# A change to a kernel

A Trainium2 kernel in raw Bass. Each change is traced through the code before it is run; then its result is given, and at the end why.

## The inputs

From the reference program:

~~~python
kernel_name = 'mk_decoder_preln_d1_seqx_r8_4acd30'
~~~

The reference program's inputs, by name, type and shape:

~~~text
x: float32 [32, 56, 256]
ctx_2048: float32 [32, 1500, 256]
mask_BxS2_ik0: int32 [32, 1500]
L0_attn_gamma: float32 [256]
L0_attn_Wq: float32 [256, 2048]
L0_attn_Wkv: float32 [256, 256]
L0_attn_Wo: float32 [2048, 256]
L0_xattn_Wq: float32 [256, 256]
L0_xattn_bq: float32 [256]
L0_xattn_Wk: float32 [256, 256]
L0_xattn_bk: float32 [256]
L0_xattn_Wv: float32 [256, 256]
L0_xattn_bv: float32 [256]
L0_xattn_Wo: float32 [256, 256]
L0_xattn_bo: float32 [256]
L0_xattn_ln_gamma: float32 [256]
L0_xattn_ln_beta: float32 [256]
L0_xattn_residual_scale: float32 []
L0_ffn_gate_w: float32 [1024, 256]
L0_ffn_gate_b: float32 [1024]
L0_ffn_val_w: float32 [1024, 256]
L0_ffn_val_b: float32 [1024]
L0_ffn_out_w: float32 [256, 1024]
L0_ffn_out_b: float32 [256]
~~~

## The kernel

This version passes the check below. Parts that the changes do not touch are left out, as marked.

~~~python
from contextlib import ExitStack
import numpy as np
import concourse.bass as bass
from concourse import mybir
from concourse.alu_op_type import AluOpType as ALU
F32 = mybir.dt.float32
F32R = mybir.dt.float32r
BF16 = mybir.dt.bfloat16
I32 = mybir.dt.int32
ACT = mybir.ActivationFunctionType
X = mybir.AxisListType.X
P = 128
BATCH, S, D = 32, 56, 256
T_CTX = 1500
DC = D // P
ROWS = 2 * S
PAIRS = BATCH // 2
AH, DH = 16, 128
XH, HD = 16, 16
HG, HJ = 4, 4
HR, HE = 4, 2
HID = 4 * D
EPS = 1e-5
GROUP = 4
GROUPS = BATCH // GROUP
GP = GROUP // 2
GR = GROUP * S
AU = AH // 2
SP = 64
RING = 3
TOTALS = (4, 8, 12)
N_EARLY = 8
N_LATE = 6
WEIGHTS_AT = 13
TILE = 125
CHUNK = 500
CT = CHUNK // TILE
BC = T_CTX // CHUNK
BT = T_CTX // TILE
PC = 2 * BC
PT = 2 * BT
# ... lines 42 to 49 stand in the diff
VW = 2 * HD
ROUND = 12582912.0
LIMIT_LO, LIMIT_HI = float(np.exp(-50.0)), float(np.exp(50.0))
def wait_apart(eng, sem, value, open_sem):
    if not isinstance(value, int):
        value = eng.to_reg(value)
    eng.wait_ge(open_sem, 1)
    eng.wait_ge(sem, value)
class Chain:
    def __init__(self, eng, sem, base=0):
        self.eng, self.sem, self.base, self.n = eng, sem, base, 0
    def inc(self, ins):
        self.n += 1
        ins.then_inc(self.sem, 1)
    def value(self):
        return self.base + self.n
    def wait(self):
        self.eng.wait_ge(self.sem, self.value())
    def __call__(self, ins):
        self.inc(ins)
        self.wait()
def block_a(nc, dram, keep, early):
    rows, queries, gate_q, val_q, out_q, w_scale = keep
    w_raw = early.raw
    ctx = ExitStack()
    with ctx:
        def sb(name, shape, dt=F32):
            return ctx.enter_context(nc.sbuf_tensor(name, shape, dt))
        def sem(name):
            return ctx.enter_context(nc.semaphore(name))
        w_q = sb("w_q", [P, DC, AH * DH])
        early.share(w_q[:, :, :].rearrange("p c n -> p (c n)"))
        w_kv = sb("w_kv", [P, DC, 2 * DH])
        w_oh = sb("w_oh", [P, AH, D], F32R)
        w_ol = sb("w_ol", [P, AH, D], F32R)
        w_xq = sb("w_xq", [P, DC, D])
        b_xq = sb("b_xq", [P, DC])
        gamma = sb("gamma", [P, DC])
        cos = sb("cos", [P, S])
        sin = sb("sin", [P, S])
        causal = sb("causal", [P, S])
        ident = sb("ident_a", [P, P])
        ones = sb("ones_a", [P, P])
        w_sum = sb("w_sum", [P, 3])
        w_inv = sb("w_inv", [P, 3])
        stats = sb("stats", [ROWS, PAIRS, 6])
        moments = sb("moments", [ROWS, PAIRS, 2])
# ... lines 97 to 175 left out
        half = AU // 2
        units = [("norm", 0), ("kv", 0)] + [("q", 0, u) for u in range(half)] + [("norm", 1)]
        units += [("q", 0, u) for u in range(half, AU)] + [("kv", 1)]
        for p in range(PAIRS):
            g, j = divmod(p, GP)
# ... lines 181 to 187 left out
            if p in TOTALS:
                units += [("total", TOTALS.index(p))]
# ... lines 190 to 220 left out
        def _(sp):
# ... lines 222 to 232 left out
            for first, last, raw in O_PARTS:
                sp.dma_start(raw.rearrange("p (h n) -> p h n", n=D),
                             dram["attn_Wo"].rearrange("(h p) n -> p h n", p=P)[:, first:last, :]).then_inc(wo_in, 16)
# ... lines 236 to 259 left out
        def _(pool):
# ... lines 261 to 301 left out
            for u in range(AU):
                sines(("q", 0, u))
                if u == half - 1:
                    power1(2)
            sines(("kv", 1))
            for p in range(PAIRS):
                g, j = divmod(p, GP)
# ... lines 309 to 329 left out
        def _(dve):
            chain = Chain(dve, step_a)
            def norm_stats(first, last):
                for p in range(first, last):
                    chain.inc(nc.vector.bn_stats(stats[:, p, :], rows[:, p, :]))
                chain.wait()
                for p in range(first, last):
                    chain.inc(nc.vector.bn_aggr(moments[:, p, :], stats[:, p, :]))
                chain.wait()
                nc.vector.tensor_scalar(var_eps[:, first:last], moments[:, first:last, 1], 1.0 + EPS, EPS * EPS,
# ... lines 340 to 413 left out
            def quantise(n, part):
# ... lines 415 to 418 left out
                elif part == 1:
# ... lines 420 to 426 left out
                elif part == 2:
# ... lines 428 to 440 left out
            for u in range(1, half):
# ... lines 442 to 445 left out
            for u in range(half, AU):
# ... lines 447 to 450 left out
            for p in range(PAIRS):
                g, j = divmod(p, GP)
# ... lines 453 to 489 left out
        def _(act):
# ... lines 491 to 512 left out
            def exps(p):
# ... lines 514 to 550 left out
            for u in range(AU):
                if u == half:
# ... lines 553 to 556 left out
            for p in range(PAIRS):
                g, j = divmod(p, GP)
# ... lines 559 to 563 left out
                exps(p)
                if p == PAIRS - 1:
                    early.split_high(nc, act, early_w_in, early_w_high, early_ctx_in[0], early_high)
# ... lines 567 to 590 left out
        def _(pe):
# ... lines 592 to 628 left out
            def scores(p):
                g, j = divmod(p, GP)
                wait_rotated(pe, ROT[("kv", g)])
                if p:
                    pe.wait_ge(scores_read, p)
                for u in range(AU):
                    wait_rotated(pe, ROT[("q", g, u)])
                    for b in range(2):
                        for h in range(2):
                            ins = nc.tensor.matmul(score_ps[SP * h:SP * h + SP, b, u * S:(u + 1) * S],
                                                   qT[g % 2][:, u, 2 * j + b, h, :], keyT[g % 2][:, 2 * j + b, :],
                                                   start=True, stop=True, skip_group_check=True)
                ins.then_inc(scores_done, 1)
# ... lines 642 to 650 left out
            def out_heads(p, k):
                g, j = divmod(p, GP)
# ... lines 653 to 661 left out
            def out_rows(p):
# ... lines 663 to 665 left out
                if p < PLAIN:
                    for first, last, raw in O_PARTS:
                        for h in range(first, last):
                            ins = nc.tensor.matmul(to[0:ROWS, 0:D], out_plain(h // AU)[:, h % AU, :],
                                                   raw[:, D * (h - first):D * (h - first + 1)], start=(h == 0),
# ... lines 671 to 711 left out
            for u in range(AU):
                if u == half:
# ... lines 714 to 718 left out
            for p in range(PAIRS):
                g, j = divmod(p, GP)
                more = [AU // 2 * j + k for k in range(AU // 2)] if g + 1 < GROUPS else []
                scores(p)
# ... lines 723 to 730 left out
                if p in TOTALS:
                    total(TOTALS.index(p))
# ... lines 733 to 771 left out
class Early:
    def __init__(self, sb):
# ... lines 774 to 782 left out
        self.top = sb("top", [TILE, BATCH, BT])
# ... lines 784 to 788 left out
    def share(self, room):
        n = 2 * DC * D
        self.w_f = room[:, 0:n].rearrange("p (k c n) -> p k c n", k=2, c=DC)
        self.mask_i = room[0:TILE, n:n + BATCH * BT].bitcast(I32).rearrange("p (b t) -> p b t", b=BATCH)
# ... lines 793 to 803 left out
    def split_high(self, nc, act, w_in, w_high, ctx_in, high_ready):
        act.wait_ge(w_in, 32)
        for k in range(2):
            nc.scalar.copy(self.w_h[:, k, :, :], self.w_f[:, k, :, :]).then_inc(w_high, 1)
        act.wait_ge(ctx_in, 16)
        for k in range(DC):
            nc.scalar.copy(self.high[:, k, :], self.ring(0)[:, k, :]).then_inc(high_ready, 1)
    def split_low(self, nc, pool, high_ready):
        for k in range(DC):
            pool.wait_ge(high_ready, k + 1)
            nc.gpsimd.tensor_tensor(self.low[:, k, :], self.ring(0)[:, k, :], self.high[:, k, :].bitcast(F32), ALU.subtract)
    def spread_queries(self, nc, pool, queries):
        for n in range(2):
            for k in range(DC):
                nc.gpsimd.tensor_tensor(
                    self.spread[n][:, k, :, :],
                    queries[:, k, n * S:(n + 1) * S].unsqueeze(1).to_broadcast([P, HE, S]),
                    self.head_of[:, :].unsqueeze(2).to_broadcast([P, HE, S]), ALU.mult)
    def set_up(self, nc, dve, chain, w_high, loaded):
        dve.wait_ge(w_high, 2)
        for k in range(2):
            nc.vector.tensor_tensor(self.w_l[:, k, :, :], self.w_f[:, k, :, :],
                                    self.w_h[:, k, :, :].bitcast(F32), ALU.subtract)
        dve.wait_ge(loaded, 16 * N_EARLY)
        chain(nc.vector.tensor_scalar(self.top[:, :, :], self.mask_i, 0.5, LIMIT_HI, ALU.is_gt, ALU.mult))
        chain.inc(nc.vector.tensor_scalar(self.top[:, :, :], self.top[:, :, :], LIMIT_LO, None, ALU.add))
        chain(nc.vector.tensor_scalar(self.res[:, :], self.res[:, :], 0.0, 0.3, ALU.max, ALU.min))
        chain.inc(nc.vector.tensor_scalar(self.b_xo[:, :], self.b_xo[:, :], self.res[:, 0:1], None, ALU.mult))
def block_b(nc, dram, out, keep, early):
    rows, queries, gate_q, val_q, out_q, w_scale = keep
    ctx = ExitStack()
    with ctx:
        def sb(name, shape, dt=F32):
            return ctx.enter_context(nc.sbuf_tensor(name, shape, dt))
        def sem(name):
            return ctx.enter_context(nc.semaphore(name))
        raw = [early.ring(0), early.ring(1), sb("raw2", [P, DC, CHUNK])]
        high = [early.high, sb("high1", [P, DC, CHUNK], F32R)]
        low = [early.low, sb("low1", [P, DC, CHUNK], F32R)]
        w_h, w_l, b_k, spread, top = early.w_h, early.w_l, early.b_k, early.spread, early.top
        head_of, ident_h, b_v, b_xo, res, part = early.head_of, early.ident_h, early.b_v, early.b_xo, early.res, early.part
        w_xo = sb("w_xo", [P, HG // 2, D])
        ln_gamma = sb("ln_gamma", [ROWS, D])
        ln_beta = sb("ln_beta", [ROWS, D])
        gate_b = sb("gate_b", [ROWS, HID])
        val_b = sb("val_b", [ROWS, HID])
# ... lines 850 to 856 stand in the diff
        delta = sb("delta", [ROWS, D])
        x3 = sb("x3", [ROWS, D])
        x3_bias = sb("x3_bias", [ROWS, D])
        z3 = sb("z3", [ROWS, D])
        stats = sb("stats_b", [ROWS, 6])
        moments = sb("moments_b", [ROWS, 2])
        var_eps = sb("var_eps_b", [ROWS, 1])
        rstd = sb("rstd_b", [ROWS, 1])
        minus_half = sb("minus_half_b", [ROWS, 1])
        amax = sb("amax", [ROWS, 2])
        spread3 = sb("spread3", [ROWS, 1])
        quant = sb("quant", [ROWS, 2])
        dequant = sb("dequant", [ROWS, 3])
        xq = sb("xq", [ROWS, D], BF16)
        xqT = sb("xqT", [P, DC, ROWS], BF16)
        gate = sb("gate", [ROWS, HID])
        sig = sb("sig", [ROWS, HID])
        hidden = sb("hidden", [ROWS, HID])
        hq = sb("hq", [ROWS, HID], BF16)
        hqT = sb("hqT", [P, HID // P, ROWS], BF16)
        y_out = sb("y_out", [ROWS, D])
        score_ps = ctx.enter_context(nc.psum_tensor("score_ps", [P, HR, 512], F32))
        proj_ps = [ctx.enter_context(nc.psum_tensor(f"proj_ps{n}", [P, 512], F32)) for n in range(2)]
        sum_ps = ctx.enter_context(nc.psum_tensor("sum_ps", [P, HG, S], F32))
        side_ps = ctx.enter_context(nc.psum_tensor("side_ps", [P, 512], F32))
        ctx_in = [sem(f"ctx_in{n}") for n in range(3)]
        late_in = sem("late_in")
        setup_p = sem("setup_p")
        high_ready = sem("high_ready")
        low_ready = sem("low_ready")
        piece_ready = sem("piece_ready")
        keys_ready = sem("keys_ready")
        vals_ready = sem("vals_ready")
        spread_ready = sem("spread_ready")
        scores_ready = sem("scores_ready")
        exps_ready = sem("exps_ready")
        probs_ready = sem("probs_ready")
        probs_used = sem("probs_used")
        sums_read = sem("sums_read")
        tail_step = sem("tail_step")
        div_step = sem("div_step")
        side_ready = sem("side_ready")
        side_read = sem("side_read")
        heads_ready = sem("heads_ready")
        var_ready = sem("var_ready_b")
        rstd_ready = sem("rstd_ready_b")
# ... lines 903 to 911 left out
        LAST = PAIRS - 1
# ... lines 913 to 917 left out
        def up_ps(p, n):
            return score_ps[0:ROWS, n - 2, :] if p == LAST else side_ps[0:ROWS, :]
        block = ctx.enter_context(nc.Block())
        @block.sync
        def _(sp):
# ... lines 923 to 937 left out
            def body(i, first, last):
                for c in range(PC):
                    if last and c >= 3:
                        break
                    if PC * i + c:
                        sp.wait_ge(low_ready, DC * (PC * i + c))
                    load(c % 3, 2 * i + 1 + c // BC, c)
                if not first:
                    store(i - 1)
            body(0, True, False)
            for i in range(1, LAST):
                body(i, False, False)
            body(LAST, False, True)
            store(LAST)
            sp.wait_ge(out_stored, 16 * PAIRS)
        @block.gpsimd
        def _(pool):
# ... lines 955 to 968 left out
                        queries[:, k, n * S:(n + 1) * S].unsqueeze(1).to_broadcast([P, HE, S]),
                        head_of[:, :].unsqueeze(2).to_broadcast([P, HE, S]), ALU.mult).then_inc(spread_ready, 1)
            def add_beta(p):
                if p == 0:
                    pool.wait_ge(late_in, 16 * N_LATE)
                nc.gpsimd.tensor_tensor(rows[:, p, :], rows[:, p, :], ln_beta[:, :], ALU.add).then_inc(rows_ready, 1)
            def add_bias(p):
                pool.wait_ge(x3_ready, p + 1)
                nc.gpsimd.tensor_tensor(x3_bias[:, :], x3[:, :], out_b[:, :], ALU.add).then_inc(bias_ready, 1)
            def power(n):
                pool.wait_ge(var_ready, n + 1)
                nc.gpsimd.tensor_tensor(rstd[:, :], var_eps[:, :], minus_half[:, :], ALU.pow).then_inc(rstd_ready, 1)
            def body(i, first, last):
                for c in range(PC):
                    if not (last and c >= PC - 2):
                        pool.wait_ge(piece_ready, 4 * (PC * i + c + 1))
                        split_low(PC * i + c + 2, (c + 2) % 3, 2 * i + (c + 2) // 3 + 1, c % 2)
                    if c == 0 and not first:
                        pool.wait_ge(scores_ready, NT * i)
                        spread_queries(2 * i + 1, 1)
                    if c == 1 and not first:
                        power(2 * (i - 1))
                        power(2 * (i - 1) + 1)
                        add_bias(i - 1)
                    if c == 3:
                        add_beta(i)
                    if c == 3 and not last:
                        pool.wait_ge(scores_ready, NT * i + BN)
                        spread_queries(2 * i + 2, 0)
            split_low(1, 1, 1, 1)
            body(0, True, False)
            for i in range(1, LAST):
                body(i, False, False)
            body(LAST, False, True)
            power(2 * LAST)
            power(2 * LAST + 1)
            add_bias(LAST)
        @block.scalar
        def _(act):
            def split_high(ring, load_n, r, k):
                wait_chunk(act, ring, load_n)
                nc.scalar.copy(high[r][:, k, :], raw[ring][:, k, :]).then_inc(high_ready, 1)
            def keys_out(x, p, r):
                act.wait_ge(piece_ready, 4 * x + p + 1)
                nc.scalar.activation(keys[r][:, p, :], proj_ps[p][:, 0:CHUNK], ACT.Identity,
                                     bias=b_k[:, p:p + 1]).then_inc(keys_ready, 1)
# ... lines 1015 to 1022 stand in the diff
                act.wait_ge(gate_ready, 2 * p + k + 1)
# ... lines 1024 to 1041 stand in the diff
                keys_out(0, p, 0)
            body(0, True, False)
            for i in range(1, LAST):
                body(i, False, False)
            body(LAST, False, True)
            for k in range(2):
                gate_tanh(LAST, k)
        @block.vector
        def _(dve):
            def values_copy(x, q, r):
                dve.wait_ge(piece_ready, 4 * x + q + 3)
                nc.vector.tensor_copy(vals[r][:, 2 * q:2 * q + 2, :, 0:HD],
                                      proj_ps[q][0:TILE, :].rearrange("p (k h d) -> p k h d", k=2, d=HD))\
# ... lines 1055 to 1061 stand in the diff
            def read_sums(i, k):
                even, odd = sum_ps[:, 0::2, :], sum_ps[:, 1::2, :]
                chain = Chain(dve, div_step, DIVS * (2 * i + k))
                dve.wait_ge(probs_used, NT * i + BN * (k + 1))
                chain.inc(nc.vector.tensor_scalar(totals[:, k, :, :], odd, part[:, 0:1], None, ALU.mult))
                chain(nc.vector.tensor_scalar(sums[:, k, :, :], odd, part[:, 1:2], None, ALU.mult))
                chain.inc(nc.vector.scalar_tensor_tensor(totals[:, k, :, :], even, part[:, 1:2], totals[:, k, :, :],
                                                         ALU.mult, ALU.add))
                chain(nc.vector.scalar_tensor_tensor(sums[:, k, :, :], even, part[:, 0:1], sums[:, k, :, :],
                                                     ALU.mult, ALU.add))
                nc.vector.sem_inc(sums_read, 1)
                assert chain.n == READS
            def divide(p, k):
                chain = Chain(dve, div_step, DIVS * (2 * p + k) + READS)
                chain(nc.vector.stream_shuffle(totals[:, k, :, :].rearrange("p a s -> p (a s)"),
                                               totals[:, k, :, :].rearrange("p a s -> p (a s)"), SWAP))
                chain(nc.vector.reciprocal(totals[:, k, :, :], totals[:, k, :, :]))
                chain(nc.vector.tensor_tensor(sums[:, k, :, :], sums[:, k, :, :], totals[:, k, :, :], ALU.mult))
                assert READS + chain.n == DIVS
                nc.vector.tensor_tensor(heads[:, :, k, :], sums[:, k, :, :],
                                        b_v[:, :].unsqueeze(2).to_broadcast([P, HG // 2, S]), ALU.add)\
                  .then_inc(heads_ready, 1)
            def side(p, n):
                dve.wait_ge(side_ready, SIDES * p + n + 1)
            def tail_steps(p, first):
                chain = Chain(dve, tail_step, TAIL * p)
                def moments_of(src):
                    chain.inc(nc.vector.bn_stats(stats[:, :], src))
                    chain.wait()
                    chain(nc.vector.bn_aggr(moments[:, :], stats[:, :]))
                    nc.vector.tensor_scalar(var_eps[:, :], moments[:, 1:2], EPS, None, ALU.add).then_inc(var_ready, 1)
                def project():
                    side(p, 0)
                    nc.vector.scalar_tensor_tensor(delta[:, :], side_ps[0:ROWS, 0:D], res[:, 0:1], b_xo[:, :],
                                                   ALU.mult, ALU.add).then_inc(side_read, 1)
                    dve.wait_ge(side_read, SIDES * p + 1)
                    moments_of(delta[:, :])
                def add_delta():
                    chain(nc.vector.scalar_tensor_tensor(delta[:, :], delta[:, :], moments[:, 0:1], ln_gamma[:, :],
                                                         ALU.subtract, ALU.mult))
                    dve.wait_ge(rstd_ready, 2 * p + 1)
                    dve.wait_ge(rows_ready, p + 1)
                    nc.vector.scalar_tensor_tensor(x3[:, :], delta[:, :], rstd[:, 0:1], rows[:, p, :],
                                                   ALU.mult, ALU.add).then_inc(x3_ready, 1)
                    dve.wait_ge(x3_ready, p + 1)
                    moments_of(x3[:, :])
                    chain(nc.vector.tensor_scalar(z3[:, :], x3[:, :], moments[:, 0:1], None, ALU.subtract))
# ... lines 1109 to 1122 left out
                def quantise_hidden():
                    chain(nc.vector.tensor_reduce(amax[:, 1:2], hidden[:, :], X, ALU.max, apply_absolute_value=True))
                    chain(nc.vector.tensor_scalar(amax[:, 1:2], amax[:, 1:2], 1e-5, 1.0 / 127.0, ALU.max, ALU.mult))
                    chain(nc.vector.reciprocal(quant[:, 1:2], amax[:, 1:2]))
                    quantise(1, hidden[:, :], hq[:, :])
                    chain.inc(nc.vector.tensor_scalar(dequant[:, 2:3], amax[:, 1:2], w_scale[0:ROWS, 2:3], None, ALU.mult))
                def rows_turned():
                    side(p, 1)
                    nc.vector.tensor_copy(xqT[:, :, :].rearrange("p c n -> p (c n)"),
                                          side_ps[:, 0:ROWS].bitcast(BF16)).then_inc(side_read, 1)
                def gates(k):
                    side(p, 2 + k)
                    chain.wait()
                    nc.vector.scalar_tensor_tensor(gate[:, 512 * k:512 * k + 512], up_ps(p, 2 + k), dequant[:, 0:1],
                                                   gate_b[:, 512 * k:512 * k + 512], ALU.mult, ALU.add)\
                      .then_inc(gate_ready, 1)
                    dve.wait_ge(gate_ready, 2 * p + k + 1)
                    nc.vector.sem_inc(side_read, 1)
                def values_(k):
                    side(p, 4 + k)
                    chain.inc(nc.vector.scalar_tensor_tensor(
                        hidden[:, 512 * k:512 * k + 512], up_ps(p, 4 + k), dequant[:, 1:2],
                        val_b[:, 512 * k:512 * k + 512], ALU.mult, ALU.add))
                    chain.wait()
                    nc.vector.sem_inc(side_read, 1)
                def silu(k):
                    h = slice(512 * k, 512 * k + 512)
                    dve.wait_ge(sig_ready, 2 * p + k + 1)
                    chain(nc.vector.scalar_tensor_tensor(sig[:, h], sig[:, h], 1.0, gate[:, h], ALU.add, ALU.mult))
                    chain(nc.vector.scalar_tensor_tensor(hidden[:, h], sig[:, h], 0.5, hidden[:, h], ALU.mult, ALU.mult))
                def hidden_turned():
                    side(p, 6)
                    nc.vector.tensor_copy(hqT[:, :, :].rearrange("p c n -> p (c n)"),
                                          side_ps[:, 0:HID // P * ROWS // 2].bitcast(BF16)).then_inc(side_read, 1)
                def finish():
                    side(p, 7)
                    chain.wait()
                    if not first:
                        dve.wait_ge(out_stored, 16 * p)
                    dve.wait_ge(bias_ready, p + 1)
                    nc.vector.scalar_tensor_tensor(y_out[:, :], side_ps[0:ROWS, 0:D], dequant[:, 2:3], x3_bias[:, :],
                                                   ALU.mult, ALU.add).then_inc(out_ready, 1)
                    dve.wait_ge(out_ready, p + 1)
                    nc.vector.sem_inc(side_read, 1)
                    assert chain.n == TAIL
                return {0: lambda: divide(p, 0), 1: lambda: divide(p, 1), 2: project, 3: add_delta, 4: quantise_rows,
# ... lines 1169 to 1198 stand in the diff
                values_copy(0, q, 0)
            body(0, True, False)
            dve.wait_ge(late_in, 16 * N_LATE)
# ... lines 1202 to 1209 stand in the diff
                    step()
        @block.tensor
        def _(pe):
            def piece(x, p, r, cold=False):
                if p == 0 and x:
                    pe.wait_ge(low_ready, DC * x)
                if p >= 2:
                    pe.wait_ge(keys_ready, 2 * x + p - 1)
                elif not cold:
                    pe.wait_ge(vals_ready, 2 * x + p - 1)
                if p < 2:
                    terms = [(w_h, high), (w_h, low), (w_l, high)]
                    for n, (w, part) in enumerate(terms):
                        for k in range(DC):
                            ins = nc.tensor.matmul(proj_ps[p][:, 0:CHUNK], w[:, 0, k, p * P:(p + 1) * P],
                                                   part[r][:, k, :], start=(n == 0 and k == 0),
                                                   stop=(n == 2 and k == DC - 1))
                else:
                    terms = [(high, w_h), (high, w_l), (low, w_h)]
                    for q in range(2):
                        at = (2 * (p - 2) + q) * TILE
                        for n, (part, w) in enumerate(terms):
                            for k in range(DC):
                                ins = nc.tensor.matmul(proj_ps[p - 2][0:TILE, q * D:(q + 1) * D],
                                                       part[r][:, k, at:at + TILE], w[:, 1, k, :],
                                                       start=(n == 0 and k == 0), stop=(n == 2 and k == DC - 1))
                ins.then_inc(piece_ready, 1)
            def scores(i, t, warm):
                c, at = t // 2, 2 * (t % 2)
                if t % 2 == 0:
                    pe.wait_ge(keys_ready, 2 * (PC * i + c) + 2)
                if t % BN == 0 and i:
                    pe.wait_ge(spread_ready, DC * (2 * i + t // BN - 1))
                if warm:
                    pe.wait_ge(exps_ready, NT * i + t)
                for half in range(2):
                    for k in range(DC):
                        for r in range(HR):
                            to = half * QW + k * HE * S
                            ins = nc.tensor.matmul(
                                score_ps[0:TILE, r, to:to + HE * S],
                                keys[c % 2][32 * r:32 * r + 32, k, (at + half) * TILE:(at + half + 1) * TILE],
                                spread[t // BN][32 * r:32 * r + 32, k, :, :].rearrange("p e s -> p (e s)"),
                                start=True, stop=True)
                ins.then_inc(scores_ready, 1)
            def value_and_ones(r, tile, head):
                at = (tile * XH + head) * VW - (HD if head // HJ % 2 else 0)
                return vals[r][:, :, :, :].rearrange("p t h v -> p (t h v)")[:, at:at + VW]
            def add_up(i, t, warm):
                c, at = t // 2, 2 * (t % 2)
                b = t // BN
                pe.wait_ge(vals_ready, 2 * (PC * i + c) + t % 2 + 1)
                if t % BN == 0 and warm:
                    pe.wait_ge(sums_read, 2 * i + b)
                for half in range(2):
                    pe.wait_ge(probs_ready, 2 * (NT * i + t) + half + 1)
                    for g in range(HG):
                        for h in range(HJ):
                            k, r, e = (HJ * g + h) // (HR * HE), (HJ * g + h) // HE % HR, h % HE
# ... lines 1269 to 1275 stand in the diff
            def side(p, n, ready, value):
                if n:
                    pe.wait_ge(side_read, SIDES * p + n)
                pe.wait_ge(ready, value)
            def tail_steps(p):
                def project():
                    side(p, 0, heads_ready, 2 * p + 2)
                    for a in range(HG // 2):
                        ins = nc.tensor.matmul(side_ps[0:ROWS, 0:D], heads[:, a, :, :].rearrange("p k s -> p (k s)"),
                                               w_xo[:, a, :], start=(a == 0), stop=(a == HG // 2 - 1))
                    ins.then_inc(side_ready, 1)
                def turn_rows():
                    side(p, 1, xq_ready, p + 1)
                    for c in range(DC):
                        ins = nc.tensor.transpose(side_ps[:, c * ROWS // 2:(c + 1) * ROWS // 2].bitcast(BF16),
                                                  xq[:, c * P:(c + 1) * P], ident_h[0:ROWS, 0:ROWS])
                    ins.then_inc(side_ready, 1)
                def up(n, w, k):
                    if p == LAST:
                        pe.wait_ge(exps_ready, NT * PAIRS)
                        pe.wait_ge(side_read, SIDES * p + 2)
                    else:
                        side(p, n, side_read, SIDES * p + 2)
                    for c in range(DC):
                        ins = nc.tensor.matmul(up_ps(p, n), xqT[:, c, :], w[:, c, 512 * k:512 * k + 512],
                                               start=(c == 0), stop=(c == DC - 1))
                    ins.then_inc(side_ready, 1)
                def turn_hidden():
                    side(p, 6, hq_ready, p + 1)
                    for c in range(HID // P):
                        ins = nc.tensor.transpose(side_ps[:, c * ROWS // 2:(c + 1) * ROWS // 2].bitcast(BF16),
                                                  hq[:, c * P:(c + 1) * P], ident_h[0:ROWS, 0:ROWS])
                    ins.then_inc(side_ready, 1)
                def down():
                    side(p, 7, side_read, SIDES * p + 7)
                    for c in range(HID // P):
                        ins = nc.tensor.matmul(side_ps[0:ROWS, 0:D], hqT[:, c, :], out_q[:, c, :],
                                               start=(c == 0), stop=(c == HID // P - 1))
                    ins.then_inc(side_ready, 1)
                return {2: project, 5: turn_rows, 6: lambda: up(2, gate_q, 0), 7: lambda: up(3, gate_q, 1),
                        8: lambda: up(4, val_q, 0), 9: lambda: up(5, val_q, 1), 11: turn_hidden, 12: down}
            def spare(n):
# ... lines 1318 to 1342 stand in the diff
            body(0, True, False)
            pe.wait_ge(late_in, 16 * N_LATE)
            for i in range(1, LAST):
                body(i, False, False)
            body(LAST, False, True)
            spare(6)
            add_up(LAST, NT - 1, True)
            steps = tail_steps(LAST)
            spare(14)
            steps[2]()
            spare(22)
            steps[5]()
            spare(1)
            for t in range(6, 10):
                steps[t]()
            spare(33)
            steps[11]()
            spare(3)
            steps[12]()
def build(nc, dram, out):
    ctx = ExitStack()
    with ctx:
        def sb(name, shape, dt=F32):
            return ctx.enter_context(nc.sbuf_tensor(name, shape, dt))
        keep = (sb("rows", [ROWS, PAIRS, D]), sb("queries", [P, DC, BATCH * S]), sb("gate_q", [P, DC, HID], BF16),
                sb("val_q", [P, DC, HID], BF16), sb("out_q", [P, HID // P, D], BF16), sb("w_scale", [P, 3]))
        early = Early(sb)
        block_a(nc, dram, keep, early)
        block_b(nc, dram, out, keep, early)
def constants():
    inv_freq = (1.0 / np.float32(10000.0) ** (np.arange(0, DH, 2, dtype=np.float32) / np.float32(DH))).astype(np.float32)
    angle = np.arange(S, dtype=np.float32)[:, None] * inv_freq[None, :]
    cos, sin = np.cos(angle).astype(np.float32).T, np.sin(angle).astype(np.float32).T
    row = np.arange(P)
    pos = np.arange(P) % SP
    return {
        "c_ident": np.eye(P, dtype=np.float32),
        "c_ident_h": np.eye(P, dtype=mybir.dt.np(BF16)),
        "c_cos": np.concatenate([cos, cos], 0),
        "c_sin": np.concatenate([-sin, sin], 0),
        "c_causal": np.where(np.arange(S)[None, :] > pos[:, None], np.float32(-3e38), np.float32(0)).astype(np.float32),
        "c_part": np.stack([row % (2 * HD) < HD, row % (2 * HD) >= HD], 1).astype(np.float32),
        "c_head_of": (row[:, None] // HD % HE == np.arange(HE)[None, :]).astype(np.float32),
    }
def kernel(x, ctx_2048, mask_BxS2_ik0, L0_attn_gamma, L0_attn_Wq, L0_attn_Wkv, L0_attn_Wo, L0_xattn_Wq, L0_xattn_bq,
           L0_xattn_Wk, L0_xattn_bk, L0_xattn_Wv, L0_xattn_bv, L0_xattn_Wo, L0_xattn_bo, L0_xattn_ln_gamma,
           L0_xattn_ln_beta, L0_xattn_residual_scale, L0_ffn_gate_w, L0_ffn_gate_b, L0_ffn_val_w, L0_ffn_val_b,
# ... lines 1390 to 1393 left out
    arrays = {
        "x": a(x).reshape(BATCH * S, D),
        "ctxT": a(ctx_2048).transpose(0, 2, 1),
        "mask": a(mask_BxS2_ik0).reshape(BATCH, BT, TILE).transpose(2, 0, 1),
# ... lines 1398 to 1415 left out
~~~

## The check

Each version is built for the chip and then run in the instruction-level simulator with its race detector on. The run must end, and the outputs must be finite and agree with the reference within bounds. A version can fail by a data race, a semaphore race, a deadlock, NaN or inf, wrong values, a read of memory that it has not written, or a refusal by the build. The simulator fills memory that was never written with NaN and refuses most reads of bytes that still belong to an earlier tile. The race detector takes semaphore waits and drains, with what follows from them, as order. Queue order serves between TensorE's matmuls and transposes, except in the row-tile case below; on another engine it does not order a compute instruction's write after an earlier compute instruction's read, whatever the distance. It also counts as data races, when nothing orders them, two engines on one PSUM bank and 32-partition quadrant, reads included; two matmuls from different row tiles of one tiling mode into one bank and quadrant; and two Pool instructions in which different Q7 cores both read or both write the same 16 partitions, the cores being counted from each operand's start partition. A wait on an engine's compute instruction covers its earlier compute instructions. Most reads of SBUF or PSUM bytes last written under another tensor's name are refused, padding included.

## Change 1, to the kernel above

~~~diff
--- before.py
+++ after.py
@@ -42,8 +42,8 @@
 QW = DC * HE * S
 NT = PT // 2
 BN = BT // 2
-GATES = (7, 8)
-AFTER = (2, 5)
+TWINS = NT // 2
+SLOTS = 3
 SWAP = [(n + HD) % (2 * HD) for n in range(2 * HD)]
 READS = 4
 DIVS = 7
@@ -850,7 +850,7 @@
         out_b = sb("out_b", [ROWS, D])
         keys = [sb(f"keys{n}", [P, DC, CHUNK]) for n in range(2)]
         vals = [sb(f"vals{n}", [TILE, CT, XH, VW]) for n in range(2)]
-        exps = [sb(f"exps{n}", [TILE, 2, HR, QW]) for n in range(2)]
+        exps = [sb(f"exps{n}", [TILE, 2, HR, QW]) for n in range(SLOTS)]
         sums = sb("sums_b", [P, 2, HG // 2, S])
         totals = sb("totals", [P, 2, HG // 2, S])
         heads = sb("heads", [P, HG // 2, 2, S])
@@ -1015,8 +1015,8 @@
             def exp_twin(i, t, warm):
                 act.wait_ge(scores_ready, NT * i + t + 1)
                 if warm:
-                    act.wait_ge(probs_used, NT * i + t - 1)
-                nc.scalar.activation(exps[t % 2][:, :, :, :].rearrange("p h r n -> p r h n"),
+                    act.wait_ge(probs_used, NT * i + t - SLOTS + 1)
+                nc.scalar.activation(exps[t % SLOTS][:, :, :, :].rearrange("p h r n -> p r h n"),
                                      score_ps[0:TILE, :, 0:2 * QW].rearrange("p r (h n) -> p r h n", h=2),
                                      ACT.Exp, scale=0.25).then_inc(exps_ready, 1)
             def gate_tanh(p, k):
@@ -1024,18 +1024,19 @@
                 nc.scalar.activation(sig[:, 512 * k:512 * k + 512], gate[:, 512 * k:512 * k + 512], ACT.Tanh,
                                      scale=0.5).then_inc(sig_ready, 1)
             def body(i, first, last):
-                for t in range(NT):
-                    c, half = divmod(t, 2)
-                    x = PC * i + c
-                    exp_twin(i, t, not first or t >= 2)
-                    if half == 0:
-                        for p in range(DC):
-                            if not (last and c == PC - 1):
-                                keys_out(x + 1, p, (c + 1) % 2)
-                            if not (last and c >= PC - 2):
-                                split_high((c + 2) % 3, 2 * i + (c + 2) // 3 + 1, c % 2, p)
-                    if not first and t in GATES:
-                        gate_tanh(i - 1, GATES.index(t))
+                for m in range(TWINS):
+                    x = PC * i + m
+                    exp_twin(i, 2 * m, not first or 2 * m >= SLOTS)
+                    if not first and m == 4:
+                        gate_tanh(i - 1, 1)
+                    exp_twin(i, 2 * m + 1, not first or 2 * m + 1 >= SLOTS)
+                    for p in range(DC):
+                        if not (last and m == PC - 1):
+                            keys_out(x + 1, p, (m + 1) % 2)
+                        if not (last and m >= PC - 2):
+                            split_high((m + 2) % 3, 2 * i + (m + 2) // 3 + 1, m % 2, p)
+                    if not first and m == 3:
+                        gate_tanh(i - 1, 0)
             for k in range(DC):
                 split_high(1, 1, 1, k)
             for p in range(2):
@@ -1055,7 +1056,7 @@
                   .then_inc(vals_ready, 1)
             def limit(i, t, half):
                 dve.wait_ge(exps_ready, NT * i + t + 1)
-                tile = exps[t % 2][:, half, :, :].rearrange("p r n -> p (r n)")
+                tile = exps[t % SLOTS][:, half, :, :].rearrange("p r n -> p (r n)")
                 n, at = 2 * i + t // BN, 2 * (t % BN) + half
                 nc.vector.tensor_scalar(tile, tile, LIMIT_LO, top[:, n, at:at + 1], ALU.max, ALU.min)\
                   .then_inc(probs_ready, 1)
@@ -1169,30 +1170,30 @@
                         5: rows_turned, 6: lambda: gates(0), 7: lambda: gates(1), 8: lambda: (values_(0), silu(0)),
                         9: lambda: (values_(1), silu(1)), 10: quantise_hidden,
                         11: hidden_turned, 12: finish}
+            HIDDEN = 10
             TAIL = 2 + 1 + 2 + 2 + 3 + 1 + 2 + 2 + 4 + 3 + 1 + 1
             def body(i, first, last):
                 tail = {} if first else tail_steps(i - 1, False)
-                for t in range(NT):
-                    c, half = divmod(t, 2)
+                for m in range(TWINS):
+                    e, o = 2 * m, 2 * m + 1
+                    if e == HIDDEN and e in tail:
+                        tail[e]()
                     for k in range(2):
-                        if t:
-                            limit(i, t - 1, k)
-                        elif not first:
-                            limit(i - 1, NT - 1, k)
-                    if t == 1 and not first:
+                        limit(i, e, k)
+                    if e == 0 and not first:
                         read_sums(i - 1, 1)
-                    if t == BN + 1:
+                    if e == BN:
                         read_sums(i, 0)
-                    if t in tail and t not in AFTER:
-                        tail[t]()
-                    if last and t == BN + 3:
+                    if e in tail and e != HIDDEN:
+                        tail[e]()
+                    for k in range(2):
+                        limit(i, o, k)
+                    if o in tail:
+                        tail[o]()
+                    if last and o == BN + 3:
                         divide(i, 0)
-                    for q in range(2) if half == 1 and not (last and c == PC - 1) else ():
-                        if q == 1 and t in tail and t in AFTER:
-                            tail[t]()
-                        values_copy(PC * i + c + 1, q, (c + 1) % 2)
-                    if half == 0 and t in tail and t in AFTER:
-                        tail[t]()
+                    for q in range(2) if not (last and m == PC - 1) else ():
+                        values_copy(PC * i + m + 1, q, (m + 1) % 2)
                 if not first:
                     tail[NT]()
             for q in range(2):
@@ -1202,8 +1203,6 @@
             for i in range(1, LAST):
                 body(i, False, False)
             body(LAST, False, True)
-            for half in range(2):
-                limit(LAST, NT - 1, half)
             read_sums(LAST, 1)
             for t, step in tail_steps(LAST, False).items():
                 if t:
@@ -1269,7 +1268,7 @@
                             col = (k * HE + e) * S
                             ins = nc.tensor.matmul(
                                 sum_ps[32 * h:32 * h + VW, g, :], value_and_ones(c % 2, at + half, HJ * g + h),
-                                exps[t % 2][:, half, r, col:col + S],
+                                exps[t % SLOTS][:, half, r, col:col + S],
                                 start=(t % BN == 0 and half == 0 and g == 0),
                                 stop=(t % BN == BN - 1 and half == 1), skip_group_check=True)
                 ins.then_inc(probs_used, 1)
@@ -1318,25 +1317,35 @@
                 keep_clock(nc, early.idle, proj_ps[0][:, :], n)
             def body(i, first, last):
                 tail = {} if first else tail_steps(i - 1)
-                for t in range(NT):
-                    c, half = divmod(t, 2)
-                    scores(i, t, not first or t >= 1)
-                    if t in tail and t not in AFTER:
-                        tail[t]()
-                    if not (last and c == PC - 1):
-                        for p in (2 * half, 2 * half + 1):
-                            piece(PC * i + c + 1, p, (c + 1) % 2)
-                    if t in tail and t in AFTER:
-                        tail[t]()
-                    if last and c == PC - 1:
+                for m in range(TWINS):
+                    e, o = 2 * m, 2 * m + 1
+                    x, r = PC * i + m + 1, (m + 1) % 2
+                    scores(i, e, not first or e >= 1)
+                    for n in (e - 2, e - 1):
+                        if n >= 0:
+                            add_up(i, n, not first or n >= BN)
+                        elif not first:
+                            add_up(i - 1, NT + n, True)
+                    if first and m == 0:
+                        piece(x, 0, r)
+                        piece(x, 1, r)
+                    scores(i, o, True)
+                    if e in tail:
+                        tail[e]()
+                    if not (first and m == 0) and not (last and m == PC - 1):
+                        piece(x, 0, r)
+                        piece(x, 1, r)
+                    if o in tail:
+                        tail[o]()
+                    if not (last and m == PC - 1):
+                        piece(x, 2, r)
+                        piece(x, 3, r)
+                    else:
                         pe.wait_ge(vals_ready, 2 * PC * PAIRS)
                         spare(3)
-                    if t == NT - 1 and not first:
+                        add_up(i, e, True)
+                    if o == NT - 1 and not first:
                         tail[NT]()
-                    if t:
-                        add_up(i, t - 1, not first or t - 1 >= BN)
-                    elif not first:
-                        add_up(i - 1, NT - 1, True)
             for p in range(4):
                 piece(0, p, 0, cold=True)
             pe.wait_ge(setup_p, 3)
~~~

### Trace

1. The hunks in order:
 - Constants: `GATES` and `AFTER` go; `TWINS = NT // 2` and `SLOTS = 3` come.
 - `exps`: two SBUF slots become three.
 - `exp_twin`: the slot becomes `t % SLOTS`, and the `probs_used` wait becomes `NT*i + t - SLOTS + 1`.
 - Scalar `body`: tiles go in pairs; `keys_out` and `split_high` follow the odd tile; the `gate_tanh` calls move.
 - `limit` and `add_up`: slot index only.
 - Vector `body`: `limit` of the current tiles instead of the previous one; `read_sums`, `tail`, `divide` and `values_copy` are reordered (semaphores `div_step`, `sums_read`, `probs_ready`, `vals_ready`).
 - Vector end: the last two `limit` calls go.
 - Tensor `body`: `add_up` runs in pairs, after `scores(e)`; pieces and tail steps are reordered.

2. Constants. S=56, T_CTX=1500, TILE=125, so BT=12, PT=24, NT=12, BN=6, PC=6, TWINS=6 and QW=2·2·56=224. One `exps` slot is 2·4·224·4 = 7168 bytes per partition, so growth is 7 KiB. `keep` is about 42 KiB and the printed block_b tensors about 94 KiB. The Early tensors are partly left out, but their visible ones (ring, high, low, w_h, w_l, top) add roughly 25 KiB, which is far from the usable 208 KiB. Space raises no concern.

3. Does the third slot keep its readers safe? `exp_twin(i, t)` overwrites slot t%3, last used by tile t-3, whose `add_up` brings `probs_used` to NT·i+t-2. The wait is `NT * i + t - SLOTS + 1` = NT·i+t-2. NT=12 is divisible by 3, so the slot number runs on across i. In i=0 the tiles 0, 1 and 2 need no wait: `2*m >= SLOTS` first holds at t=4, and `2*m+1 >= SLOTS` at t=3. The new slot's first write is the activation for t=2, before `limit` reads it behind `exps_ready`. This closes.

4. Can the scalar and tensor queues block each other? For m=1, i=0, the PE order is scores(2), add_up(0), add_up(1), scores(3), pieces 0 and 1, pieces 2 and 3. exp(3) needs `probs_used` ≥ 1, which add_up(0) supplies. scores(3) needs `exps_ready` ≥ 3, from exp(2), whose slot is fresh. add_up(1) needs `probs_ready` ≥ 4, from the Vector's `limit(0, 1, k)` in its m=0 trip. piece(x,2) waits `keys_ready` ≥ 2x+1, and `keys_out(x,0)` follows exp(o), whose scores came earlier on PE. At m=0 of i=0, pieces 0 and 1 of chunk 1 precede scores(1) and wait `vals_ready` 2 and 3-1=2 or less, met by the two `values_copy(0, q, 0)` calls before the body. There is no cycle here.

5. Is `vals` overwritten while still read? `values_copy(PC*i+m+1)` writes slot (m+1)%2, last read by add_up of tiles 2m-2 and 2m-1. Those precede the pieces of chunk m+1 on PE, and the copy waits `piece_ready` 4x+q+3. The Trainium skill's tensor-engine page says matmuls start and complete in program order, so that wait covers them. Closed.

6. The `sum_ps` handshake. add_up(i,6) waits `sums_read` ≥ 2i+1. `read_sums(i,0)` now runs at e==6 on the Vector, after `limit(6)`, and waits `probs_used` ≥ 12i+6, supplied by add_up(5) in PE's m=3 trip. add_up(6) comes at m=4. At m=0 of i≥1, `read_sums(i-1,1)` waits `probs_used` ≥ 12i, supplied by add_up(i-1, 11) right after scores(i,0). These cross-engine counts are satisfiable.

7. `read_sums` also has an inner chain: `chain = Chain(dve, div_step, DIVS * (2 * i + k))`, with READS=4 increments. `divide(p,k)` uses base `DIVS * (2 * p + k) + READS` with three more, so DIVS=7. The bases are absolute, so `div_step` must see read(p,0), divide(p,0), read(p,1), divide(p,1) in that order. Does the new Vector body keep it?
 - Before, for i≥1: at t=0 `tail[0]` = `divide(p,0)` ran; at t=1 came `read_sums(i - 1, 1)` and then `tail[1]`. The order held.
 - Now, at m=0: `limit(i, 0, k)`, then `if e == 0 and not first: read_sums(i - 1, 1)`, and only then `if e in tail and e != HIDDEN: tail[e]()`, which is `divide(i-1, 0)`. The order is reversed.

8. By numbers, i=0: `tail` is empty, so no divide runs. `read_sums(0, 0)` at m=3 has base 0; its waits are 2 and 4, and `div_step` ends at 4. The only other divide in a body is `if last and o == BN + 3`, which i=0 does not take. In i=1, m=0: `read_sums(0, 1)` has base 7·(0+1)=7. Its first instruction raises `div_step` to 5 (n=1). The next goes through `chain(...)`, raises it to 6 with n=2, and then waits for 7+2=9.

9. Could anything else supply the missing three? In the printed lines only `read_sums` and `divide` increment `div_step`, both on the Vector queue. The three increments due are those of `divide(0,0)`, which stands behind this wait on the same engine. The Vector queue therefore stops for ever on `div_step` ≥ 9 with the value 6. `sums_read` stays at 1, so PE's add_up(1,0), which needs 2, stops at m=1; scalar and DMA work then dries up. Left-out lines 1109–1122 lie inside tail_steps, whose steps come after this point for i=1 and cannot run.

10. The remaining places. In the last pair `divide(LAST,0)` at o=9 precedes `read_sums(LAST,1)`, so that order is right. gate_tanh(1) at m=4 needs gates(1) from the Vector's o=7 step, which comes earlier. PE's tail[6] needs `side_read` 2 from the o=5 step. None of these adds an earlier failure. In body 0 the `exps`, `vals`, `keys` and score PSUM accesses keep their waits, as in steps 3 to 6, so no race precedes the stop.

11. Weighing: the slot change, the PSUM handshake and the piece order hold. The swap of `read_sums(i-1, 1)` and `divide(i-1, 0)` against absolute chain bases is certain on every schedule and is met in the second body. The forecast is a hang: the Vector waits for `div_step` 9 while it stands at 6.

Verdict before the run: it deadlocks (chance of passing: 3 in 100).

### Result

The version deadlocked.

~~~text
DeadlockException: Deadlock detected!
simulate(): machine quiescent with 7 timeline(s) still parked — deadlock:
  Core 0: DVE waits for an instruction of its own.
  Core 0: DVE is stuck at I-7332 (TensorScalarPtr, kernel.py:1069): div_step (Sem174) is 6 and must be >= 9. DVE I-7332 (TensorScalarPtr, kernel.py:1069) would add 1, but DVE is stuck at it; 217 more instructions would add to it.
  Core 0: PE is stuck at I-11231 (EventSemaphore, just before kernel.py:1269): sums_read (Sem172) is 1 and must be >= 2. DVE I-7335 (EventSemaphore, just before kernel.py:1077) would add 1, but comes 2 instructions after I-7332, where DVE is stuck; 30 more instructions would add to it.
  Core 0: ACT is stuck at I-5943 (EventSemaphore, just before kernel.py:1019): scores_ready (Sem168) is 15 and must be >= 16. PE I-11316 (Matmult, kernel.py:1248) would add 1, but comes 81 instructions after I-11231, where PE is stuck; 176 more instructions would add to it.
  Core 0: PL is stuck at I-5034 (EventSemaphore, just before kernel.py:963): high_ready (Sem162) is 16 and must be >= 17. ACT I-5948 (TensorCopy, kernel.py:1010) would add 1, but comes 3 instructions after I-5943, where ACT is stuck; 173 more instructions would add to it.
  Core 0: SP is stuck at I-4765 (DMACopy, kernel.py:924): low_ready (Sem163) is 16 and must be >= 18. PL I-5035 (TensorTensor, kernel.py:963) would add 1, but comes 1 instruction after I-5034, where PL is stuck; 173 more instructions would add to it.
~~~

## Trying a fix

Steps 7 and 8 found it: the Vector stands in `read_sums(0, 1)` at kernel.py:1069, with `div_step` 6 against 9, ahead of `divide(0, 0)`. PE's `sums_read` 1 against 2 follows. `tail[0]` must precede `read_sums(i - 1, 1)`; the other printed pairs already keep that order.

~~~diff
--- before.py
+++ after.py
@@ -1181,10 +1181,10 @@
                     for k in range(2):
                         limit(i, e, k)
-                    if e == 0 and not first:
-                        read_sums(i - 1, 1)
                     if e == BN:
                         read_sums(i, 0)
                     if e in tail and e != HIDDEN:
                         tail[e]()
+                    if e == 0 and not first:
+                        read_sums(i - 1, 1)
                     for k in range(2):
                         limit(i, o, k)
~~~

`divide(i - 1, 0)` now brings `div_step` to the base that `read_sums(i - 1, 1)` expects, and `divide(i - 1, 1)` still follows at o = 1. `divide` waits only on Vector work, so PE's `add_up(i - 1, 11)` is not held. The patch adds no space and no count. The risk left is a second fault in the tail steps, which had not yet run with the new order; their printed waits can be met, so a pass is likely. Chance of passing: 88 in 100.

The patched version passed the check.

The run confirms the cause and the forecast: the patch cures the fault, and the tail steps behind it also pass in this schedule. Lines 1109 to 1122 of those steps are left out, so for them the forecast rested on code that is not printed, and the run settles it. No chip ran it. `read_sums(i - 1, 1)` now follows the chained steps of `divide(i - 1, 0)`, so `sums_read` rises after them; that order is what the absolute bases ask for. The third slot and the paired tiles stay.

## Why change 1 failed

The deciding rule is in the code's own counts: `read_sums` and `divide` share `div_step` through absolute bases, so each call is correct only when the semaphore already stands at its base. A wait whose missing increments stand behind it on the same queue can never be met.

Before the change, `tail[0]` ran at t=0 and `read_sums(i - 1, 1)` only at t=1, which kept the order.

A chip would hang too: the wait is unsatisfiable by the code, and the Trainium skill's hang page lists such waits as a cause.

The trace in hindsight. The forecast was right, by the real cause. Step 7 decided it, finding the reversed order, and step 8 computed the values that the message prints. Step 9's follow-on stop in `add_up(1, 0)` is also in the message.

One loose count, which holds as a bound: step 4 says the early pieces "wait `vals_ready` 2 and 3-1=2 or less". For x=1, `2 * x + p - 1` gives 1 for p=0 and 2 for p=1; the two `values_copy(0, q, 0)` calls still meet both.

Steps 2 and 9 leaned in part on left-out lines: the build accepted the space, and the message's I-7332 and 217 more instructions are just the 218 increments that the printed `read_sums` and `divide` calls still owe (16 · 2 · 7 - 6), all of them behind the wait on the Vector queue. That the patched version passes bears out the trace on the third `exps` slot, the piece order and `sum_ps`: the patch leaves the slots and the pieces alone and moves only the `read_sums(i - 1, 1)` call.

To carry over. When a schedule change moves calls that share one semaphore through absolute bases, replay the queue's calls in their new order across the body boundary and check that each base equals the count already reached.
